# A change to a kernel

A Trainium2 kernel in raw Bass. Each change is traced through the code before it is run; then its result is given, and at the end why.

## The inputs

From the reference program:

~~~python
kernel_name = 'mk_perceiver_d1_seqx_r2_c8b27d'
~~~

The reference program's inputs, by name, type and shape:

~~~text
x: float32 [1, 512, 512]
ctx_1024: float32 [1, 8192, 512]
fside_BxSxS2_0: float32 [1, 512, 8192]
L0_xattn_Wq: float32 [512, 512]
L0_xattn_bq: float32 [512]
L0_xattn_Wk: float32 [512, 512]
L0_xattn_bk: float32 [512]
L0_xattn_Wv: float32 [512, 512]
L0_xattn_bv: float32 [512]
L0_xattn_beta_risk: float32 []
L0_xattn_beta_prio: float32 []
L0_xattn_beta_impl: float32 []
L0_attn_W_qkv: float32 [1536, 512]
L0_attn_b_qkv: float32 [1536]
L0_ffn_gate_w: float32 [8, 512]
L0_ffn_experts_gate_up: float32 [8, 1408, 512]
L0_ffn_experts_down: float32 [8, 512, 704]
L0_ffn_shared_gate_w: float32 [1408, 512]
L0_ffn_shared_up_w: float32 [1408, 512]
L0_ffn_shared_down_w: float32 [512, 1408]
L0_ffn_shared_expert_gate_w: float32 [1, 512]
~~~

## The kernel

This version passes the check below. Parts that the changes do not touch are left out, as marked.

~~~python
import itertools
from contextlib import ExitStack
import concourse.bass as bass
from concourse import mybir
F32 = mybir.dt.float32
F32R = mybir.dt.float32r
ALU = mybir.AluOpType
ACT = mybir.ActivationFunctionType
AX_X = mybir.AxisListType.X
P = 128
D = 512
S = 512
T = 8192
KC = D // P
ST = S // P
# ... lines 16 to 19 left out
SH = 11
LEAD = 8
CH = 3
WIDE = (256, 256, 192)
HALF = NI - 5 * P
MORE = 7
NU = E + MORE
RAW = 6
EPS = 1e-5
SCALE = float(D) ** -0.5
NEG = -1.0e30
HL = 3
LATE = 4 * KC
LATE_FROM = 16
EARLY = 48
KEY = 6
GROUP = 4
AHEAD = 2
WARM = 8
WARM3 = (1, 3)
R2 = 4
# ... lines 41 to 46 stand in the diff
    with ExitStack() as scope:
        KB = 1024
        base = 16512
        def at(name, shape, dt, kb):
            return nc.alloc_sbuf_tensor_at(name, shape, dt, offset=base + int(kb * KB))
        def sem(name):
            return scope.enter_context(nc.semaphore(name))
# ... lines 54 to 62 left out
        mv = at("mv", [P, ST, 2], F32, 10.25)
        std = at("std", [P, ST], F32, 10.3125)
        rstd = at("rstd", [P, ST], F32, 10.34375)
        beta = at("beta", [P, 1], F32, 10.375)
        mcol = at("mcol", [P, ST], F32, 10.40625)
        nbias = at("nbias", [P, ST], F32, 10.4375)
        rowsum = at("rowsum", [P, ST], F32, 10.46875)
        rinv = at("rinv", [P, ST], F32, 10.5)
        betas = at("betas", [P, 3], F32, 10.53125)
        lg = at("lg", [P, ST, E + 1], F32, 10.5625)
# ... lines 73 to 79 stand in the diff
        first_row = at("first_row", [P, E], F32, 11.84375)
        extra_row = at("extra_row", [P, E], F32, 11.875)
        home_s = at("home_s", [P, 1], mybir.dt.int32, 11.90625)
        gate_col = at("gate_col", [P, ST], F32, 10.90625)
        mcol_hi = at("mcol_hi", [P, ST], F32R, 10.9375)
        mcol_lo = at("mcol_lo", [P, ST], F32R, 10.96875)
        qk_hi = at("qk_hi", [P, KC, S], F32R, 12)
# ... lines 87 to 95 left out
        d_hi = [at(f"d_hi{s}", [P, 2, D], F32R, kb) for s, kb in enumerate((64, 12))]
        d_lo = [at(f"d_lo{s}", [P, 2, D], F32R, kb) for s, kb in enumerate((20, 24))]
        p32 = [at(f"p32{s}", [P, 2, S], F32, kb) for s, kb in enumerate((32, 40))]
        p_hi = [at(f"p_hi{s}", [P, 2, S], F32R, kb) for s, kb in enumerate((36, 44))]
        p_lo = [at(f"p_lo{s}", [P, 2, S], F32R, kb) for s, kb in enumerate((16, 68))]
# ... lines 101 to 146 left out
        bqkv_b = at("bqkv_b", [P, D], F32, 198)
        w_hi = [at(f"w_hi{s}", [P, 3, D], F32R, kb) for s, kb in enumerate((160, 24, 36))]
        w_lo = [at(f"w_lo{s}", [P, 3, D], F32R, kb) for s, kb in enumerate((166, 30, 42))]
        h_hi = at("h_hi", [P, 2, S], F32R, 48)
        h_lo = at("h_lo", [P, 2, S], F32R, 52)
        gated = at("gated", [P, 2, S], F32, 56)
        hid32 = at("hid32", [P, 2, S], F32, 60)
# ... lines 154 to 169 stand in the diff
        hid_e = at("hid_e", [P, CH, 2 * P], F32, 60)
        hh_e = at("hh_e", [P, CH, 2 * P], F32R, 48)
        hl_e = at("hl_e", [P, CH, 2 * P], F32R, 52)
        cmp_gt = at("cmp_gt", [P, ST, E * E], F32, 64)
        cmp_ge = at("cmp_ge", [P, ST, E * E], F32, 65)
        slot_row = at("slot_row", [P, P], F32, 68)
        chosen = at("chosen", [P, 2, ST, E], F32, 68.5)
# ... lines 177 to 181 left out
        token_col = at("token_col", [P, ST], F32, 71)
# ... lines 183 to 185 left out
        extra_from = at("extra_from", [P, E], F32, 151.3125)
        rank_of = at("rank_of", [P, CH, E], F32, 151.34375)
        hot_e = at("hot_e", [P, MORE, E], F32, 151.4375)
        which32 = at("which32", [P, MORE], F32, 151.65625)
        which = at("which", [P, MORE], mybir.dt.int32, 151.6875)
        last_expert = at("last_expert", [P, 1], mybir.dt.int32, 11.625)
        last32 = at("last32", [P, 1], F32, 11.65625)
# ... lines 193 to 201 stand in the diff
        ones16 = at("ones16", [P, P], mybir.dt.bfloat16, 204.25)
        taken16 = at("taken16", [P, ST, E], mybir.dt.bfloat16, 204.5)
# ... lines 204 to 213 stand in the diff
        def gate_bank(n):
            return (n + (n >= LEAD)) % 2
        key_loaded = sem("key_loaded")
        weights_loaded = [sem(f"weights_loaded{k}") for k in range(KC)]
        wv_loaded, wqkv_loaded, bqkv_loaded, out_stored = sem("wv_loaded"), sem("wqkv_loaded"), sem("bqkv_loaded"), sem("out_stored")
        x_loaded = [sem(f"x_loaded{st}") for st in range(ST)]
        ring1_full = [sem(f"ring1_full{s}") for s in range(U)]
        ring2_full = [sem(f"ring2_full{s}") for s in range(R2)]
        raw_full = [sem(f"raw_full{s}") for s in range(RAW)]
# ... lines 223 to 241 left out
        sum_psum, cT_even, cT_odd, o_psum = sem("sum_psum"), sem("cT_even"), sem("cT_odd"), sem("o_psum")
        sum_read = sem("sum_read")
        qkv_psum, qk2_ready, v_ready = sem("qkv_psum"), sem("qk2_ready"), sem("v_ready")
        qk2_lo_ready, v_hi_ready, v_lo_ready, pT_lo_ready = sem("qk2_lo_ready"), sem("v_hi_ready"), sem("v_lo_ready"), sem("pT_lo_ready")
        scale_ready, logitT_psum, lgT_ready = sem("scale_ready"), sem("logitT_psum"), sem("lgT_ready")
        sc_psum, nbias_ready, probs_ready, pT_psum, pT_ready, y_psum = sem("sc_psum"), sem("nbias_ready"), sem("probs_ready"), sem("pT_psum"), sem("pT_ready"), sem("y_psum")
        logit_psum, logit_ready, gexp_ready = sem("logit_psum"), sem("logit_ready"), sem("gexp_ready")
# ... lines 249 to 255 stand in the diff
        dn_last_ready = sem("dn_last_ready")
        y_ready, y_stored = sem("y_ready"), sem("y_stored")
        met_loaded = [sem(f"met_loaded{st}") for st in range(ST)]
        turned_psum, xg_hi_ready, xg_lo_ready = sem("turned_psum"), sem("xg_hi_ready"), sem("xg_lo_ready")
        home_ready = sem("home_ready")
        up_psum, silu_e_done, prod_e_done, hT_psum, hh_ready, hl_ready = sem("up_psum"), sem("silu_e_done"), sem("prod_e_done"), sem("hT_psum"), sem("hh_ready"), sem("hl_ready")
        y_psum_e, out_psum, added, met_added = sem("y_psum_e"), sem("out_psum"), sem("added"), sem("met_added")
        down_hi_ready, down_lo_ready = sem("down_hi_ready"), sem("down_lo_ready")
# ... lines 264 to 270 left out
        def _(sp):
# ... lines 272 to 288 left out
            sp.dma_start(betas[:, :], betas_in.to_broadcast([P, 3])).then_inc(key_loaded, 16)
            sp.dma_start(bv_b[:, :], bv_in.to_broadcast([P, D])).then_inc(late_small, 16)
            sp.dma_start(gate[:, :, :], gate_in).then_inc(late_small, 16)
            def load_first(s):
                sp.dma_start(ring1[:, s, :, :], stream1[s]).then_inc(ring1_full[s], 16)
            sp.dma_start(bq_b[:, :], bq_in.to_broadcast([P, D])).then_inc(bias_parts, 16)
            sp.dma_start(wk_t[:, :, :], wk_t_in).then_inc(bias_parts, 16)
            for s in range(U):
                sp.dma_start(ring1[:, s, :, :], stream1[s]).then_inc(ring1_full[s], 16)
            def refill1(first, last):
                with sp.Fori(first, last) as g:
# ... lines 300 to 312 stand in the diff
            refill1(1, 3)
            sp.wait_ge(bias_terms, KC + 1)
            sp.dma_start(key_bias_row.rearrange("o (p k) -> p (o k)", p=P), bk_wq[:, :]).then_inc(key_loaded, 16)
            refill1(3, 4)
            sp.wait_ge(key_loaded, 80)
            sp.dma_start(bk_row[:, :], key_bias_row.to_broadcast([P, D])).then_inc(key_loaded, 16)
            refill1(4, 8)
# ... lines 320 to 322 left out
            def refill2(first, last):
                with sp.Fori(first, last) as g:
# ... lines 325 to 335 left out
            for n in range(RAW):
# ... lines 337 to 340 left out
                sp.dma_start(raw_u[c][:, :, :], up_in[expert_ * 2 + c] if c < 2 else up_last_in[expert_]).then_inc(up_full[c], 16)
            def load_down(u, expert_, c, first=False):
                if not first:
                    if c < 2:
                        sp.wait_ge(dn_lo_ready, u * 2 + (c + 1 - 2))
                    else:
                        sp.wait_ge(dn_last_ready, u)
# ... lines 348 to 361 stand in the diff
            sp.wait_ge(qkv_psum, ST + 2 * KC)
            for c in range(CH):
                load_up(0, 0, c, first=True)
            for c in range(CH):
                load_down(0, 0, c, first=True)
            for n in range(RAW, SH):
                sp.wait_ge(down_lo_ready, n - RAW + 1)
                sp.dma_start(raw[:, n % RAW, :, :], shared_in[n]).then_inc(raw_full[n % RAW], 16)
# ... lines 370 to 377 stand in the diff
            extra = sp.value_load(more[0:1, 0:1], min_val=0, max_val=MORE)
            for m in range(MORE):
                with sp.If(extra > m):
                    before_ = E - 1 if m == 0 else sp.value_load(which[0:1, m - 1:m], min_val=0, max_val=E - 1)
                    load_unit(E + m, sp.value_load(which[0:1, m:m + 1], min_val=0, max_val=E - 1), before_)
            load_down(extra + (E - 1), sp.value_load(last_expert[0:1, 0:1], min_val=0, max_val=E - 1), 2)
            sp.wait_ge(y_stored, (extra + E) * 16)
# ... lines 385 to 388 left out
            for st in range(0, ST, 2):
                sp.wait_ge(added, ST + st + 1)
                sp.dma_start(out[st * P:(st + 1) * P, :], x[:, st, :]).then_inc(out_stored, 16)
            sp.wait_ge(added, ST + 5)
# ... lines 393 to 395 left out
        def _(pool):
# ... lines 397 to 413 left out
            pool.memset(blank[:, :], 0.0).then_inc(consts_ready, 1)
# ... lines 415 to 439 left out
            def low_parts(n, slot, w_slot_):
                pool.wait_ge(whi_ready, n + 1)
                pool.tensor_tensor(w_lo[w_slot_][:, 0:2, :], raw[:, slot, 0:2, :], w_hi[w_slot_][:, 0:2, :].bitcast(F32),
                                   ALU.subtract).then_inc(wlo_ready, 1)
                pool.wait_ge(down_hi_ready, n + 1)
                pool.tensor_tensor(w_lo[w_slot_][:, 2, :], raw[:, slot, 2, :], w_hi[w_slot_][:, 2, :].bitcast(F32),
                                   ALU.subtract).then_inc(down_lo_ready, 1)
            low_parts(0, 0, 0)
            pool.wait_ge(y_psum, ST)
            pool.iota(slot_row[:, :], pattern=[[1, P]], base=0, channel_multiplier=0,
# ... lines 450 to 508 stand in the diff
            act.dma_start(wq[:, 0, P:D], wq_in[:, 0, P:D]).then_inc(query_rest_loaded, 16)
            for k in range(1, 3):
                act.dma_start(wk[:, k, :], wk_in[:, k, :]).then_inc(weights_loaded[k], 16)
            def root(n, i, st):
                act.wait_ge(var_ready, (n - 1) * ST + i + 1)
                act.activation(std[:, st:st + 1], mv[:, st, 1:2], ACT.Sqrt, bias=eps[:, :]).then_inc(std_ready, 1)
            def evacuate_lnT(n, i, st, to, bank):
                cut = slice(st * P, (st + 1) * P)
                act.wait_ge(lnT_psum, (n - 1) * ST + i + 1)
                turned = ps[:, bank + st, :].rearrange("p (k c) -> p k c", k=KC)
# ... lines 519 to 522 left out
            def normal(n, i, st):
                act.wait_ge(scale_ready, (n - 1) * ST + i + 1 - (2 if n > 1 else 0) - (1 if n == 3 and i >= 2 else 0))
                to = ln_a[:, st, :] if n == 1 else ln[:, st, :] if n == 2 else rows_n[:, st, 0:D]
# ... lines 526 to 576 left out
            def probabilities(g, s):
                act.wait_ge(summed, g * R2 + (s + 1))
                act.wait_ge(shifted, g * R2 + (s + 1))
                act.activation(p32[s % 2][:, :, :], att[:, bass.ds((g * R2 + s) * 2, 2), :], ACT.Exp).then_inc(exp_done, 1)
# ... lines 581 to 587 left out
            def shift_rows(n, to, bank):
                act.wait_ge(maxb_psum, n)
                act.activation(to[:, :], ps[:, bank, :], ACT.Copy).then_inc(shift_ready, 1)
# ... lines 591 to 639 left out
            act.dma_start(bqkv_b[:, :], bqkv_in.to_broadcast([P, D])).then_inc(bqkv_loaded, 16)
# ... lines 641 to 662 left out
            def shared_sides_high(n):
                slot, w = n % RAW, n % HL
                act.wait_ge(down_done, n + (1 - HL + CREDIT))
                act.wait_ge(raw_full[slot], 16 * (n // RAW + 1))
                act.activation(w_hi[w][:, 0:2, :], raw[:, slot, 0:2, :], ACT.Copy).then_inc(whi_ready, 1)
            def shared_down_high(n):
                slot, w = n % RAW, n % HL
                act.activation(w_hi[w][:, 2, :], raw[:, slot, 2, :], ACT.Copy).then_inc(down_hi_ready, 1)
            def silu(n):
                act.wait_ge(g_psum, n + 1)
                act.wait_ge(prod_done, n + (1 - 2 + CREDIT))
                act.activation(gated[:, n % 2, :], ps[:, gate_bank(n), :], ACT.Silu).then_inc(silu_done, 1)
            def up_high(u, c):
                act.wait_ge(up_full[c], u * 16 + 16)
                act.activation(wu_hi[c][:, :, :], raw_u[c][:, :, :], ACT.Copy).then_inc(up_hi_ready, 1)
# ... lines 678 to 680 left out
            def silu_e(u, c):
                act.wait_ge(up_psum, u * CH + (c + 1))
                act.activation(gated_e[:, c, 0:WIDE[c]], ps[:, c % 2, 0:WIDE[c]], ACT.Silu).then_inc(silu_e_done, 1)
# ... lines 684 to 686 left out
            def keep(u, first=False):
# ... lines 688 to 690 left out
                act.activation(y_out[:, :], ps[:, 2, :], ACT.Copy).then_inc(y_ready, 1)
            def gathered_high(u, bank=6):
                act.wait_ge(turned_psum, u + 1)
                act.activation(xg_hi[:, :, :].rearrange("p k c -> p (k c)"), ps[:, bank, :],
                               ACT.Copy).then_inc(xg_hi_ready, 1)
            def unit(u, first=False, second=False, last=False):
                silu_e(u, 0)
                down_high(u, 1)
                if not first:
# ... lines 700 to 705 stand in the diff
                    act.wait_ge(y_psum_e, u * CH)
                down_high(u, 2)
                silu_e(u, 2)
                hidden_high(u, 1)
                if not last:
                    gathered_high(u + 1)
                    up_high(u + 1, 1)
                    hidden_high(u, 2)
                    up_high(u + 1, 2)
# ... lines 715 to 718 left out
            shared_sides_high(0)
            shared_down_high(0)
            for n, i in enumerate(DOWN):
# ... lines 722 to 726 left out
            shared_sides_high(1)
            evacuate_pT(ST - 2, DOWN[ST - 2])
            shared_down_high(1)
# ... lines 730 to 737 left out
                normal(3, n, DOWN[n])
            for n in range(2, ST):
                evacuate_lnT(3, n, DOWN[n], l_hi, 4)
            act.wait_ge(logitT_psum, 1)
            act.activation(lgT[0:2 * (E + 1), :], ps[0:2 * (E + 1), 7, :], ACT.Copy).then_inc(lgT_ready, 1)
            act.wait_ge(logit_ready, 1)
            act.activation(ex[:, :, 0:E], lg[:, :, 0:E], ACT.Exp).then_inc(gexp_ready, 1)
# ... lines 745 to 771 stand in the diff
                silu(n)
            act.wait_ge(added, ST + 2)
            act.dma_start(out[P:2 * P, :], x[:, 1, :]).then_inc(out_stored, 16)
            act.wait_ge(added, ST + 4)
            act.dma_start(out[3 * P:S, 0:D // 2], x[:, 3, 0:D // 2]).then_inc(out_stored, 16)
        @block.tensor
        def _(pe):
# ... lines 779 to 781 left out
            def turn_ln(n, i, st, src, bank):
                pe.wait_ge(ln_ready, (n - 1) * ST + i + 1)
                for k in range(KC):
                    mm = pe.transpose(ps[:, bank + st, k * P:(k + 1) * P], src[:, st, k * P:(k + 1) * P],
                                      ident[:, :])
                mm.then_inc(lnT_psum, 1)
            def product(bank, width, lhs, rhs, terms):
                for k in range(terms):
                    mm = pe.matmul(ps[:, bank, 0:width], lhs(k), rhs(k), start=(k == 0), stop=(k == terms - 1))
                return mm
            def split_product(bank, width, lhs, rhs, terms, term_ready=None):
                for k in range(terms):
# ... lines 794 to 796 left out
                    pe.matmul(ps[:, bank, 0:width], lh, rh, start=(k == 0), stop=False)
                    pe.matmul(ps[:, bank, 0:width], lh, rl, start=False, stop=False)
                    mm = pe.matmul(ps[:, bank, 0:width], ll, rh, start=False, stop=(k == terms - 1))
# ... lines 800 to 802 left out
            def keep_warm(n, bank):
                for _ in range(n):
                    pe.matmul(ps[:, bank, 0:P], ones[:, :], ones[:, :], start=True, stop=True)
# ... lines 806 to 901 left out
            def turn_maximum(tiles, bank):
                pe.wait_ge(max_done, tiles + 1)
                for q in range(ST):
                    mm = pe.transpose(ps[:, bank, q * P:(q + 1) * P], runmax[:, q * P:(q + 1) * P], ident[:, :])
# ... lines 906 to 912 left out
            def spread_late():
                pe.wait_ge(diag_ready, 2)
                pe.wait_ge(consts_ready, 5)
                for q in range(ST):
                    to = ps[:, 1, q * P:(q + 1) * P]
                    pe.matmul(to, mcol_hi[:, q:q + 1].to_broadcast([P, P]), ident_r[:, :], start=True, stop=False)
                    mm = pe.matmul(to, mcol_lo[:, q:q + 1].to_broadcast([P, P]), ident_r[:, :], start=False, stop=True)
# ... lines 920 to 1021 left out
            for n, i in enumerate(DOWN):
# ... lines 1023 to 1037 left out
            for n, i in enumerate(DOWN):
# ... lines 1039 to 1043 left out
            def side_high(n, part, bank, cols, opening):
                for k in range(KC):
                    for w in (w_hi, w_lo):
                        pe.matmul(ps[:, bank, cols], w[n][:, part, k * P:(k + 1) * P], l_hi[:, k, cols],
                                  start=(opening and k == 0 and w is w_hi), stop=False, skip_group_check=True)
            def side_begun(n, part, bank):
# ... lines 1050 to 1052 left out
                side_high(n, part, bank, first_half, True)
            def side_ended(n, part, bank, done):
                side_high(n, part, bank, second_half, False)
                for k in range(KC):
                    mm = pe.matmul(ps[:, bank, :], w_hi[n][:, part, k * P:(k + 1) * P], l_lo[:, k, :],
                                   start=False, stop=(k == KC - 1), skip_group_check=True)
                mm.then_inc(done, 1)
            turn_ln(3, 0, DOWN[0], rows_n, 4)
            keep_warm(WARM3[0], 0)
            turn_ln(3, 1, DOWN[1], rows_n, 4)
# ... lines 1063 to 1065 left out
            turn_ln(3, 2, DOWN[2], rows_n, 4)
            side_begun(1, 0, 1)
            turn_ln(3, 3, DOWN[3], rows_n, 4)
# ... lines 1069 to 1088 left out
            def side_shared(n, part, bank, done):
                split_product(bank, S, lambda k: tuple(w[n % HL][:, part, k * P:(k + 1) * P] for w in (w_hi, w_lo)),
                              lambda k: both(l_hi, l_lo, k, 0, S), KC).then_inc(done, 1)
            def up_shared(n, kept=None):
                wait_split(n)
                side_shared(n, 0, gate_bank(n), g_psum)
                if kept is not None:
                    pe.wait_ge(y_ready, kept + 1)
                side_shared(n, 1, 2 + gate_bank(n), u_psum)
            def down_shared(n):
                pe.wait_ge(h_ready, n + 1)
                pe.wait_ge(down_hi_ready, n + 1)
                pe.wait_ge(down_lo_ready, n + 1)
                for st in range(ST):
                    hi, lo = (h[:, n % 2, st * P:(st + 1) * P] for h in (h_hi, h_lo))
                    for a, b in ((hi, w_hi), (hi, w_lo), (lo, w_hi)):
                        mm = pe.matmul(ps[:, 4 + st, :], a, b[n % HL][:, 2, :],
                                       start=(n in (0, LEAD) and a is hi and b is w_hi), stop=False, skip_group_check=True)
                    if n == SH - 1:
                        mm.then_inc(out_psum, 1)
                if n < SH - 1:
                    mm.then_inc(down_done, 1)
            def up(u, c):
                pe.wait_ge(xg_lo_ready, u + 1)
                pe.wait_ge(up_lo_ready, u * CH + (c + 1))
                out_ = ps[:, c % 2, 0:2 * WIDE[c]]
                for k in range(KC):
                    pe.matmul(out_, xg_hi[:, k, :], wu_hi[c][:, k, :], start=(k == 0), stop=False)
                    pe.matmul(out_, xg_hi[:, k, :], wu_lo[c][:, k, :], start=False, stop=False)
                    mm = pe.matmul(out_, xg_lo[:, k, :], wu_hi[c][:, k, :], start=False, stop=(k == KC - 1))
# ... lines 1119 to 1125 left out
            def down(u, c):
# ... lines 1127 to 1131 left out
                for t in range(2 if c < 2 else 1):
                    hi, lo = (h[:, c, t * P:(t + 1) * P] for h in (hh_e, hl_e))
                    for i, (a, b) in enumerate(((hi, wd_hi), (hi, wd_lo), (lo, wd_hi))):
# ... lines 1135 to 1139 left out
            def turn_gathered(u, bank=6):
                pe.wait_ge(xg_full, u * 16 + 16)
                for k in range(KC):
                    mm = pe.transpose(ps[:, bank, k * P:(k + 1) * P], xgn[:, k * P:(k + 1) * P], ident[:, :])
                mm.then_inc(turned_psum, 1)
            def unit(u, first=False, last=False):
                if not first:
                    pe.wait_ge(prod_e_done, u * CH)
                up(u, 0)
# ... lines 1149 to 1157 stand in the diff
                turn_hidden(u, 1)
                if not first:
                    pe.wait_ge(y_ready, u)
                down(u, 0)
                turn_hidden(u, 2)
                down(u, 1)
            def count_places():
# ... lines 1165 to 1180 left out
            for n in range(LEAD):
                if 1 <= n < LEAD - 1:
                    up_shared(n + 1)
                if n == LEAD - 2:
                    pe.wait_ge(prod_done, LEAD - 1 + CREDIT)
                    turn_gathered(0, bank=gate_bank(n))
                down_shared(n)
            unit(0, first=True)
            pe.wait_ge(more_ready, 1)
            final = pe.value_load(more[0:1, 0:1], min_val=0, max_val=MORE) + (E - 1)
            with pe.Fori(1, final) as e:
                unit(e)
            unit(final, last=True)
            wait_split(LEAD)
            side_shared(LEAD, 0, gate_bank(LEAD), g_psum)
            down(final, 2)
            side_shared(LEAD, 1, 2 + gate_bank(LEAD), u_psum)
            for n in range(LEAD, SH):
                if n < SH - 1:
                    up_shared(n + 1, kept=final if n == LEAD else None)
                down_shared(n)
        @block.vector
        def _(dve):
# ... lines 1204 to 1208 left out
            def moments(st):
                step(dve.bn_stats(stats[:, st, :], x[:, st, :]))
                dve.bn_aggr(mv[:, st, :], stats[:, st, :]).then_inc(var_ready, 1)
# ... lines 1212 to 1215 left out
            def low_lnT(n, i, st, hi, lo, bank):
                cut = slice(st * P, (st + 1) * P)
                dve.wait_ge(lnT_ready, (n - 1) * ST + i + 1)
                turned = ps[:, bank + st, :].rearrange("p (k c) -> p k c", k=KC)
                dve.tensor_tensor(lo[:, :, cut], turned, hi[:, :, cut].bitcast(F32),
                                  ALU.subtract).then_inc(lnT_lo_ready, 1)
            def scales(n, i, st):
                dve.wait_ge(std_ready, (n - 1) * ST + i + 1)
                step(dve.reciprocal(rstd[:, st:st + 1], std[:, st:st + 1]))
                dve.tensor_scalar(nmr[:, st:st + 1], mv[:, st, 0:1], rstd[:, st:st + 1], -1.0, ALU.mult,
                                  ALU.mult).then_inc(scale_ready, 1)
            def normalize(st):
                dve.wait_ge(std_ready, st + 1)
                step(dve.reciprocal(rstd[:, st:st + 1], std[:, st:st + 1]))
                dve.tensor_scalar(ln_a[:, st, :], x[:, st, :], mv[:, st, 0:1], rstd[:, st:st + 1],
# ... lines 1231 to 1301 left out
            def shift_columns(n, bank):
                dve.wait_ge(maxT_psum, n)
                step(dve.tensor_reduce(mcol[:, :], ps[:, bank, :].rearrange("p (q c) -> p q c", q=ST), AX_X, ALU.max))
                step(dve.tensor_tensor(rowsum[:, :], mcol[:, :], nbias[:, :], ALU.add))
                step(dve.tensor_tensor(mcol[:, :], nbias[:, :], rowsum[:, :], ALU.subtract))
            def diagonal(to, of):
                return dve.tensor_tensor(to[:, :, :], ident[:, :].unsqueeze(1).to_broadcast([P, ST, P]),
                                         of.unsqueeze(2).to_broadcast([P, ST, P]), ALU.mult)
# ... lines 1310 to 1314 left out
            def shift_pair(rows, by):
                dve.tensor_tensor(rows, rows, by[:, :].unsqueeze(1).to_broadcast([P, 2, S]),
# ... lines 1317 to 1393 left out
            dve.tensor_tensor(expsum[:, :, :], expsum[:, :, :], factor[:, :].unsqueeze(1).to_broadcast([P, 2, S]),
# ... lines 1395 to 1406 left out
            with dve.Fori(2, LATE_FROM // R2) as g:
                for s in range(R2):
                    lows(g, s)
                    shift_pair(att[:, bass.ds((g * R2 + (s + AHEAD)) * 2, 2), :], shift_b)
            with dve.Fori(LATE_FROM // R2, CT // 2 // R2 - 1) as g:
                for s in range(R2):
                    lows(g, s)
                    shift_pair(att[:, bass.ds((g * R2 + (s + AHEAD)) * 2, 2), :], shift_b)
# ... lines 1415 to 1485 left out
            for n, i in enumerate(DOWN):
# ... lines 1487 to 1500 left out
            self_attended(0, DOWN[0])
            moments(DOWN[0])
            turned_low(2, DOWN[2])
            scales(3, 0, DOWN[0])
            self_attended(1, DOWN[1])
            moments(DOWN[1])
            turned_low(3, DOWN[3])
# ... lines 1508 to 1514 stand in the diff
            self_attended(3, DOWN[3])
            scales(3, 2, DOWN[2])
            moments(DOWN[3])
            scales(3, 3, DOWN[3])
            for n in range(ST):
                low_lnT(3, n, DOWN[n], l_hi, l_lo, 4)
            dve.wait_ge(logit_psum, 1)
# ... lines 1522 to 1526 left out
            step(dve.tensor_tensor(le, le, mcol[:, :].unsqueeze(2).to_broadcast([P, ST, E]), ALU.subtract))
            dve.sem_inc(logit_ready, 1)
            other = le.unsqueeze(2).to_broadcast([P, ST, E, E])
            own = le.unsqueeze(3).to_broadcast([P, ST, E, E])
# ... lines 1531 to 1534 left out
            step(dve.tensor_tensor(cmp_ge[:, :, :], cmp_ge[:, :, :],
                                   lower[:, :].unsqueeze(1).to_broadcast([P, ST, E * E]), ALU.mult))
# ... lines 1537 to 1539 left out
            def hidden(n):
                p = n % 2
                up_ = ps[:, 2 + gate_bank(n), :]
# ... lines 1543 to 1550 left out
            def token_weights():
# ... lines 1552 to 1556 left out
                step(dve.tensor_tensor(wn[:, :, 0:E], ex[:, :, 0:E], rinv[:, :].unsqueeze(2).to_broadcast([P, ST, E]),
                                       ALU.mult))
            def extra_units():
                dve.wait_ge(iota_ready, 2)
                for b in range(CH):
                    ins = dve.tensor_scalar(over[:, b, :], counts[:, ST * E:(ST + 1) * E], float((b + 1) * P), None, ALU.is_gt)
                step(ins)
                step(dve.tensor_reduce(extra_of[:, :], over[:, :, :].rearrange("p b e -> p e b"), AX_X, ALU.add))
                step(dve.tensor_reduce(most[:, :], extra_of[:, :], AX_X, ALU.add))
                earlier = cmp_gt[:, 0, :].rearrange("p (e j) -> p e j", j=E)
                low = lower[:, :].rearrange("p (e j) -> p e j", j=E)
                step(dve.tensor_tensor(earlier, low, extra_of[:, :].unsqueeze(1).to_broadcast([P, E, E]), ALU.mult))
                step(dve.tensor_reduce(extra_from[:, :], earlier, AX_X, ALU.add))
            def further_units():
                dve.tensor_copy(more[:, :], most[:, :])
                step(dve.tensor_tensor(rank_of[:, :, :], extra_from[:, :].unsqueeze(1).to_broadcast([P, CH, E]),
                                       slot_row[:, 0:CH].unsqueeze(2).to_broadcast([P, CH, E]), ALU.add))
                for m in range(MORE):
                    ins = dve.scalar_tensor_tensor(out=hot[:, m, :, :], in0=rank_of[:, :, :], scalar=float(m),
# ... lines 1576 to 1578 left out
                step(dve.tensor_tensor(which_e[:, :, :], hot_e[:, :, :],
                                       slot_row[:, 0:E].unsqueeze(1).to_broadcast([P, MORE, E]), ALU.mult))
                step(dve.tensor_reduce(which32[:, :], which_e[:, :, :], AX_X, ALU.add))
                step(dve.tensor_copy(which[:, :], which32[:, :]))
                dve.tensor_scalar(no_more[:, :], most[:, :], 0.0, float(E - 1), ALU.is_equal, ALU.mult)
                step(dve.tensor_scalar(last_m[:, :], most[:, :], 1.0, None, ALU.subtract))
# ... lines 1585 to 1588 left out
                dve.sem_inc(more_ready, 1)
            def slot_rows():
                in_unit = counts[:, 0:ST * E].rearrange("p (t e) -> p t e", e=E)
                dve.tensor_scalar(first_row[:, :], slot_row[:, 0:E], float(P), None, ALU.mult)
                dve.tensor_scalar(extra_row[:, :], extra_from[:, :], float(P), float(P * (E - 1)), ALU.mult, ALU.add)
                step(dve.tensor_scalar(in_extra[:, :, :], in_unit, float(P), None, ALU.is_ge))
                step(dve.tensor_tensor(extra_row[:, :], extra_row[:, :], first_row[:, :], ALU.subtract))
                dve.tensor_tensor(row_by[:, :, :], in_unit, first_row[:, :].unsqueeze(1).to_broadcast([P, ST, E]), ALU.add)
                step(dve.tensor_tensor(in_extra[:, :, :], in_extra[:, :, :],
                                       extra_row[:, :].unsqueeze(1).to_broadcast([P, ST, E]), ALU.mult))
                step(dve.tensor_tensor(row_by[:, :, :], row_by[:, :, :], in_extra[:, :, :], ALU.add))
                for c in range(2):
                    dve.scalar_tensor_tensor(out=carried[:, c, :, :], in0=rank[:, :, :], scalar=float(c),
                                             in1=wn[:, :, :], op0=ALU.is_equal, op1=ALU.mult)
                    ins = dve.scalar_tensor_tensor(out=chosen[:, c, :, :], in0=rank[:, :, :], scalar=float(c),
                                                   in1=row_by[:, :, :], op0=ALU.is_equal, op1=ALU.mult)
                step(ins)
# ... lines 1606 to 1614 stand in the diff
                                  ALU.subtract).then_inc(up_lo_ready, 1)
            def up_low_half(u, c, second):
                k = slice(KC // 2, KC) if second else slice(0, KC // 2)
                if not second:
                    dve.wait_ge(up_hi_ready, u * CH + (c + 1))
                ins = dve.tensor_tensor(wu_lo[c][:, k, :], raw_u[c][:, k, :], wu_hi[c][:, k, :].bitcast(F32), ALU.subtract)
                if second:
# ... lines 1622 to 1626 left out
            def gathered_low(u, bank=6):
                dve.wait_ge(xg_hi_ready, u + 1)
                dve.tensor_tensor(xg_lo[:, :, :].rearrange("p k c -> p (k c)"), ps[:, bank, :],
                                  xg_hi[:, :, :].bitcast(F32).rearrange("p k c -> p (k c)"),
                                  ALU.subtract).then_inc(xg_lo_ready, 1)
            def product_e(u, c):
                dve.wait_ge(silu_e_done, u * CH + (c + 1))
                w = WIDE[c]
# ... lines 1635 to 1648 left out
            def add_met(st):
                dve.wait_ge(met_loaded[st], 32)
                for c in range(2):
                    if c:
                        dve.wait_ge(met_added, 2 * st + 1)
                    dve.scalar_tensor_tensor(out=x[:, st, :], in0=met[:, c, st, :], scalar=weight_of[:, c, st:st + 1],
                                             in1=x[:, st, :], op0=ALU.mult, op1=ALU.add).then_inc(met_added, 1)
            def add_shared(st, part=slice(0, D)):
                dve.scalar_tensor_tensor(out=x[:, st, part], in0=ps[:, 4 + st, part], scalar=gate_col[:, st:st + 1],
                                         in1=x[:, st, part], op0=ALU.mult, op1=ALU.add).then_inc(added, 1)
# ... lines 1659 to 1665 stand in the diff
                if not last:
                    up_low_half(u + 1, 0, False)
                product_e(u, 1)
                hidden_low(u, 0)
                if not last:
                    up_low_half(u + 1, 0, True)
                product_e(u, 2)
                hidden_low(u, 1)
                if not last:
# ... lines 1675 to 1678 left out
                    up_low(u + 1, 2)
# ... lines 1680 to 1682 left out
            for n in range(LEAD):
                hidden(n)
                if n == 0:
                    dve.wait_ge(place_psum, 1)
                    step(dve.tensor_copy(counts[:, :], ps[:, 5, 0:(ST + 1) * E]))
                    dve.sem_inc(counts_read, 1)
                    token_weights()
                if n == 1:
                    extra_units()
                if n == 2:
# ... lines 1693 to 1704 stand in the diff
            final = dve.value_load(more[0:1, 0:1], min_val=0, max_val=MORE) + (E - 1)
            with dve.Fori(1, final) as e:
                unit(e)
            unit(final, last=True)
            hidden(LEAD)
            hidden(LEAD + 1)
            for st in range(ST):
                add_met(st)
            hidden(SH - 1)
# ... lines 1714 to 1718 left out
def kernel(x, ctx_1024, fside_BxSxS2_0, L0_xattn_Wq, L0_xattn_bq, L0_xattn_Wk, L0_xattn_bk, L0_xattn_Wv, L0_xattn_bv,
# ... lines 1720 to 1743 left out
    up = np.stack([sides(0, WIDE[0]), sides(WIDE[0], WIDE[1])], axis=1)
    down = np.concatenate([dn, dn[:, 5 * P:]], axis=1).reshape(E, CH, 2, P, D).transpose(0, 1, 3, 2, 4)
    b_qkv = np.asarray(L0_attn_b_qkv)
    given = {
# ... lines 1748 to 1761 left out
        "up_in": up.reshape(2 * E, P, KC, 2 * WIDE[0]),
        "up_last_in": sides(2 * WIDE[0], WIDE[2]),
# ... lines 1764 to 1772 left out
    args = {name: nc.dram_tensor(name, a.shape, mybir.dt.from_np(a.dtype), kind="ExternalInput").ap()
            for name, a in given.items()}
    result = nc.dram_tensor("result", (S, D), F32, kind="ExternalOutput").ap()
# ... lines 1776 to 1778 left out
~~~

## The check

Each version is built for the chip and then run in the instruction-level simulator with its race detector on. The run must end, and the outputs must be finite and agree with the reference within bounds. A version can fail by a data race, a semaphore race, a deadlock, NaN or inf, wrong values, a read of memory that it has not written, or a refusal by the build. The simulator fills memory that was never written with NaN and refuses most reads of bytes that still belong to an earlier tile. The race detector takes semaphore waits and drains, with what follows from them, as order. Queue order serves between TensorE's matmuls and transposes, except in the row-tile case below; on another engine it does not order a compute instruction's write after an earlier compute instruction's read, whatever the distance. It also counts as data races, when nothing orders them, two engines on one PSUM bank and 32-partition quadrant, reads included; two matmuls from different row tiles of one tiling mode into one bank and quadrant; and two Pool instructions in which different Q7 cores both read or both write the same 16 partitions, the cores being counted from each operand's start partition. A wait on an engine's compute instruction covers its earlier compute instructions. Most reads of SBUF or PSUM bytes last written under another tensor's name are refused, padding included.

## Change 1, to the kernel above

~~~diff
--- before.py
+++ after.py
@@ -41,6 +41,7 @@
 DOWN = tuple(reversed(range(ST)))
 SB = 4
 CREDIT = 3
+ROW = D + 16
 def perceiver_layer(nc, x_in, stream1, ctx_in, wq_in, wk_in, wq_t_in, wk_t_in, bq_in, bk_in, wv_in, wqkv_in, gate_in, shared_in, up_in,
                     up_last_in, down_in,
                     cols_in, bv_in, bqkv_in, betas_in, out):
@@ -73,7 +74,7 @@
         ex = at("ex", [P, ST, E + 1], F32, 10.75)
         wn = at("wn", [P, ST, E], F32, 11)
         rank = at("rank", [P, ST, E], F32, 11.25)
-        info_all = at("info_all", [P, NU, 2], F32, 11.5)
+        home_all = at("home_all", [P, NU], F32, 11.5)
         row32 = at("row32", [P, 2, ST], F32, 11.75)
         row_of = at("row_of", [P, 2, ST], mybir.dt.int32, 11.78125)
         weight_of = at("weight_of", [P, 2, ST], F32, 11.8125)
@@ -154,16 +155,16 @@
         raw = at("raw", [P, RAW, 3, D], F32, 72)
         raw_u = [at(f"raw_u{c}", [P, KC, 2 * WIDE[c]], F32, kb) for c, kb in enumerate((108, 116, 124))]
         raw_d = [at(f"raw_d{c}", [P, 2, D], F32, kb) for c, kb in enumerate((130, 134, 138))]
-        wu_hi = [at(f"wu_hi{c}", [P, KC, 2 * WIDE[c]], F32R, kb) for c, kb in enumerate((142, 72, 90))]
-        wu_lo = [at(f"wu_lo{c}", [P, KC, 2 * WIDE[c]], F32R, kb) for c, kb in enumerate((198, 80, 102))]
+        wu_hi = [at(f"wu_hi{c}", [P, KC, 2 * WIDE[c]], F32R, kb) for c, kb in enumerate((142, 64, 102))]
+        wu_lo = [at(f"wu_lo{c}", [P, KC, 2 * WIDE[c]], F32R, kb) for c, kb in enumerate((198, 72, 84))]
         wd_hi = [at(f"wd_hi{c}", [P, 2, D], F32R, kb) for c, kb in enumerate((152, 156, 16))]
         wd_lo = [at(f"wd_lo{c}", [P, 2, D], F32R, kb) for c, kb in enumerate((176, 12, 20))]
-        rows_n = at("rows_n", [P, ST, D], F32, 152)
-        xgn = at("xgn", [P, D], F32, 174)
-        y_out = at("y_out", [P, D], F32, 172)
+        rows_n = at("rows_n", [P, ST, ROW], F32, 151.75)
+        xgn = at("xgn", [P, D + 1], F32, 172)
+        y_out = at("y_out", [P, D], F32, 82)
         met = at("met", [P, 2, ST, D], F32, 108)
         xg_hi = at("xg_hi", [P, KC, P], F32R, 180)
-        xg_lo = at("xg_lo", [P, KC, P], F32R, 88)
+        xg_lo = at("xg_lo", [P, KC, P], F32R, 80)
         l_hi = at("l_hi", [P, KC, S], F32R, 182)
         l_lo = at("l_lo", [P, KC, S], F32R, 190)
         gated_e = at("gated_e", [P, CH, 2 * P], F32, 56)
@@ -193,9 +194,8 @@
         last_m = at("last_m", [P, 1], F32, 11.6875)
         no_more = at("no_more", [P, 1], F32, 11.71875)
         last_hot = at("last_hot", [P, MORE], F32, 69.46875)
-        pairs = at("pairs", [P, ST, 2, 2], F32, 151.84375)
-        most = at("most", [P, 1], F32, 151.75)
-        more = at("more", [P, 1], mybir.dt.int32, 151.78125)
+        most = at("most", [P, 1], F32, 11.5625)
+        more = at("more", [P, 1], mybir.dt.int32, 11.59375)
         gate_parts = at("gate_parts", [P, KC, 2 * (E + 1)], F32R, 200)
         lgT = at("lgT", [P, S], F32, 202)
         before = at("before", [P, P], mybir.dt.bfloat16, 204)
@@ -204,10 +204,9 @@
         nmr = at("nmr", [P, ST], F32, 204.75)
         blank = at("blank", [P, D // 2], F32, 206)
         ones_r = at("ones_r", [P, P], F32R, 207)
-        slots = nc.dram_tensor("slots", (NU * P + 1, D), F32, kind="Internal").ap()
+        slots = nc.dram_tensor("slots", (NU * P, ROW), F32, kind="Internal").ap()
         home = nc.dram_tensor("home", (2 * S + 1, D), F32, kind="Internal").ap()
         key_bias_row = nc.dram_tensor("key_bias_row", (1, D), F32, kind="Internal").ap()
-        slot_info = nc.dram_tensor("slot_info", (NU * P, 2), F32, kind="Internal").ap()
         ps = scope.enter_context(nc.psum_tensor("ps", [P, 8, 512], F32))
         def turned_hidden(c):
             return ps[:, 3 + c, 0:2 * P]
@@ -249,7 +248,7 @@
         taken_ready, place_psum, counts_read = sem("taken_ready"), sem("place_psum"), sem("counts_read")
         iota_ready, more_ready = sem("iota_ready"), sem("more_ready")
         cleared, rows_ready, xg_full = sem("cleared"), sem("rows_ready"), sem("xg_full")
-        rows_out, info_out, info_full = sem("rows_out"), sem("info_out"), sem("info_full")
+        rows_out, second_homes, home_kept = sem("rows_out"), sem("second_homes"), sem("home_kept")
         up_full = [sem(f"up_full{c}") for c in range(CH)]
         dn_full = [sem(f"dn_full{c}") for c in range(CH)]
         up_hi_ready, up_lo_ready, dn_hi_ready, dn_lo_ready = sem("up_hi_ready"), sem("up_lo_ready"), sem("dn_hi_ready"), sem("dn_lo_ready")
@@ -300,13 +299,10 @@
                     for s in range(U):
                         sp.wait_ge(att_ready, g * U + (s - U + 1 + SB))
                         sp.dma_start(ring1[:, s, :, :], stream1[g * U + s]).then_inc(ring1_full[s], 16)
-                    sp.dma_start(slots[bass.ds(g * P - P, P), :].rearrange("p (h c) -> p h c", h=2),
-                                 blank[:, :].unsqueeze(1).to_broadcast([P, 2, D // 2])).then_inc(cleared, 16)
+                    sp.dma_start(slots[bass.ds(g * P - P, P), :].rearrange("p (h c) -> p h c", h=3),
+                                 blank[:, 0:ROW // 3].unsqueeze(1).to_broadcast([P, 3, ROW // 3])).then_inc(cleared, 16)
             assert NU == CT // U - 1
             sp.wait_ge(consts_ready, 3)
-            sp.dma_start(slot_info.rearrange("(p r) c -> p (r c)", p=P), blank[:, 0:2 * NU]).then_inc(cleared, 16)
-            sp.dma_start(slots[NU * P:NU * P + 1, :].rearrange("p (h c) -> p h c", h=2),
-                         blank[0:1, :].unsqueeze(1).to_broadcast([1, 2, D // 2])).then_inc(cleared, 16)
             sp.wait_ge(key_loaded, 32)
             sp.dma_start(wq_t[:, :, :], wq_t_in).then_inc(key_loaded, 16)
             sp.dma_start(bk_b[:, :], bk_in.to_broadcast([P, D])).then_inc(key_loaded, 16)
@@ -348,14 +344,18 @@
                 sp.dma_start(raw_d[c][:, :, :], down_in[expert_ * CH + c]).then_inc(dn_full[c], 16)
             def load_rows(u, first=False):
                 if not first:
+                    sp.wait_ge(home_kept, u)
                     sp.wait_ge(turned_psum, u)
-                sp.dma_start(xgn[:, :], slots[bass.ds(u * P, P), :]).then_inc(xg_full, 16)
+                sp.dma_start(xgn[:, :], slots[bass.ds(u * P, P), 0:D + 1]).then_inc(xg_full, 16)
             def load_unit(u, expert_, expert_before, second=False):
-                load_rows(u)
+                if not second:
+                    load_rows(u)
                 load_up(u, expert_, 0)
                 if not second:
                     load_down(u - 1, expert_before, 2)
                 load_up(u, expert_, 1)
+                if second:
+                    load_rows(u)
                 load_up(u, expert_, 2)
                 load_down(u, expert_, 0)
                 load_down(u, expert_, 1)
@@ -370,8 +370,6 @@
             sp.wait_ge(rows_out, 16 * 2 * ST)
             load_rows(0, first=True)
             load_unit(1, 1, 0, second=True)
-            sp.wait_ge(info_out, 16 * 2 * ST)
-            sp.dma_start(info_all[:, :, :], slot_info.rearrange("(u p) c -> p u c", p=P)).then_inc(info_full, 16)
             with sp.Fori(2, E) as e:
                 load_unit(e, e, e - 1)
             sp.wait_ge(more_ready, 1)
@@ -450,59 +448,61 @@
                       allow_small_or_imprecise_dtypes=True).then_inc(iota_ready, 1)
             pool.iota(token_col[:, :], pattern=[[P, ST]], base=1, channel_multiplier=1,
                       allow_small_or_imprecise_dtypes=True).then_inc(iota_ready, 1)
-            def scatter_rows(first, last):
-                for c, st in itertools.islice(itertools.product(range(2), range(ST)), first, last):
+            def scatter_rows(c, first, last):
+                for st in range(first, last):
                     pool.indirect_dma_start(slots, bass.IndirectOffsetOnAxis(row_of[:, c, st:st + 1], 0),
                                             rows_n[:, st, :], None).then_inc(rows_out, 16)
-            def scatter_info(first, last):
-                for c, st in itertools.islice(itertools.product(range(2), range(ST)), first, last):
-                    pool.indirect_dma_start(slot_info, bass.IndirectOffsetOnAxis(row_of[:, c, st:st + 1], 0),
-                                            pairs[:, st, c, :], None).then_inc(info_out, 16)
             def down_last_low(u, last=False):
                 pool.wait_ge(dn_hi_ready, u * CH + CH)
                 if not last:
                     pool.wait_ge(up_lo_ready, u * CH + (CH + 1))
                 pool.tensor_tensor(wd_lo[2][:, :, :], raw_d[2][:, :, :], wd_hi[2][:, :, :].bitcast(F32),
                                    ALU.subtract).then_inc(dn_last_ready, 1)
-            for n in range(1, LEAD + 2):
+            for n in range(1, LEAD + 1):
                 if n == 2:
                     pool.wait_ge(h_ready, 1)
                 low_parts(n, n % RAW, n % HL)
                 if n == 4:
-                    pool.wait_ge(cleared, 16 * (NU + 2))
+                    pool.wait_ge(cleared, 16 * NU)
                     pool.wait_ge(rows_ready, 1)
-                    scatter_rows(0, 3)
+                    scatter_rows(0, 0, 3)
                 if n == 5:
-                    scatter_rows(3, 6)
+                    scatter_rows(0, 3, ST)
                 if n == 6:
-                    scatter_rows(6, 8)
-                if n == 8:
-                    scatter_info(0, 3)
-                if n == 9:
-                    scatter_info(3, 6)
-            down_last_low(0)
-            scatter_info(6, 8)
-            low_parts(SH - 1, (SH - 1) % RAW, (SH - 1) % HL)
+                    pool.wait_ge(rows_out, 16 * ST)
+                    pool.tensor_scalar(rows_n[:, :, D], rows_n[:, :, D], float(S), None, ALU.add).then_inc(second_homes, 1)
+                    pool.wait_ge(second_homes, 1)
+                    scatter_rows(1, 0, ST)
+            def keep_home(u):
+                pool.wait_ge(xg_full, u * 16 + 16)
+                pool.tensor_copy(home_all[:, bass.ds(u, 1)], xgn[:, D:D + 1]).then_inc(home_kept, 1)
             def send_home(u, first=False):
                 if not first:
                     pool.wait_ge(y_stored, u * 16)
-                pool.tensor_copy(home_s[:, :], info_all[:, bass.ds(u, 1), 0]).then_inc(home_ready, 1)
+                pool.wait_ge(home_kept, u + 1)
+                pool.tensor_copy(home_s[:, :], home_all[:, bass.ds(u, 1)]).then_inc(home_ready, 1)
                 pool.wait_ge(y_ready, u + 1)
                 pool.wait_ge(home_ready, u + 1)
                 pool.tensor_tensor(blank[:, 0:1], blank[:, 0:1], blank[:, 1:2], ALU.add)
                 pool.indirect_dma_start(home, bass.IndirectOffsetOnAxis(home_s[:, :], 0),
                                         y_out[:, :], None).then_inc(y_stored, 16)
+            keep_home(0)
+            keep_home(1)
+            down_last_low(0)
             pool.wait_ge(more_ready, 1)
             final = pool.value_load(more[0:1, 0:1], min_val=0, max_val=MORE) + (E - 1)
-            pool.wait_ge(info_full, 16)
             send_home(0, first=True)
+            keep_home(2)
             down_last_low(1)
             with pool.Fori(2, final) as e:
                 send_home(e - 1)
+                keep_home(e + 1)
                 down_last_low(e)
             send_home(final - 1)
             down_last_low(final, last=True)
+            low_parts(LEAD + 1, (LEAD + 1) % RAW, (LEAD + 1) % HL)
             send_home(final)
+            low_parts(SH - 1, (SH - 1) % RAW, (SH - 1) % HL)
         @block.scalar
         def _(act):
             act.dma_start(wk[:, 0, key_half[1]], wk_in[:, 0, key_half[1]]).then_inc(weights_loaded[0], 16)
@@ -700,6 +700,9 @@
                     keep(u - 1, first=second)
                 if not last:
                     up_high(u + 1, 0)
+                else:
+                    shared_sides_high(LEAD + 1)
+                    shared_down_high(LEAD + 1)
                 silu_e(u, 1)
                 hidden_high(u, 0)
                 if not first:
@@ -745,27 +748,28 @@
             act.activation(ex[:, :, E], lg[:, :, E], ACT.Exp, scale=-1.0).then_inc(gexp_ready, 1)
             for n in range(LEAD):
                 silu(n)
-                shared_sides_high(n + 2)
-                shared_down_high(n + 2)
+                if n + 2 <= LEAD:
+                    shared_sides_high(n + 2)
+                    shared_down_high(n + 2)
+                if n == LEAD - 4:
+                    up_high(0, 0)
+                if n == LEAD - 3:
+                    act.wait_ge(more_ready, 1)
+                    up_high(0, 1)
                 if n == LEAD - 2:
-                    up_high(0, 0)
-                if n == LEAD - 1:
-                    act.wait_ge(down_lo_ready, 8)
-                    up_high(0, 1)
-            gathered_high(0, bank=gate_bank(LEAD - 2))
-            act.wait_ge(down_lo_ready, 10)
-            up_high(0, 2)
+                    act.wait_ge(down_lo_ready, RAW)
+                    up_high(0, 2)
             act.wait_ge(rows_out, 16 * 2 * ST)
             down_high(0, 0)
+            gathered_high(0, bank=gate_bank(LEAD - 2))
             unit(0, first=True)
-            shared_sides_high(SH - 1)
-            shared_down_high(SH - 1)
-            act.wait_ge(more_ready, 1)
             unit(1, second=True)
             final = act.value_load(more[0:1, 0:1], min_val=0, max_val=MORE) + (E - 1)
             with act.Fori(2, final) as e:
                 unit(e)
             unit(final, last=True)
+            shared_sides_high(SH - 1)
+            shared_down_high(SH - 1)
             silu(LEAD)
             keep(final)
             for n in range(LEAD + 1, SH):
@@ -1149,9 +1153,11 @@
                 if not first:
                     down(u - 1, 2)
                 if first:
-                    pe.wait_ge(added, ST)
+                    pe.wait_ge(added, 1)
                 if not last:
                     turn_gathered(u + 1)
+                if first:
+                    pe.wait_ge(added, ST)
                 up(u, 1)
                 turn_hidden(u, 0)
                 up(u, 2)
@@ -1508,7 +1514,7 @@
             dve.wait_ge(std_ready, 2 * ST + 2)
             step(dve.reciprocal(rstd[:, DOWN[1]:DOWN[1] + 1], std[:, DOWN[1]:DOWN[1] + 1]))
             dve.wait_ge(ln_ready, 2 * ST + 1)
-            dve.tensor_scalar(rows_n[:, DOWN[1], :], x[:, DOWN[1], :], mv[:, DOWN[1], 0:1],
+            dve.tensor_scalar(rows_n[:, DOWN[1], 0:D], x[:, DOWN[1], :], mv[:, DOWN[1], 0:1],
                               rstd[:, DOWN[1]:DOWN[1] + 1], ALU.subtract, ALU.mult).then_inc(ln_ready, 1)
             self_attended(2, DOWN[2])
             moments(DOWN[2])
@@ -1606,9 +1612,7 @@
                 dve.tensor_reduce(weight_of[:, :, :], carried[:, :, :, :], AX_X, ALU.add)
                 step(dve.tensor_reduce(row32[:, :, :], chosen[:, :, :, :], AX_X, ALU.add))
                 step(dve.tensor_copy(row_of[:, :, :], row32[:, :, :]))
-                for c in range(2):
-                    dve.tensor_scalar(pairs[:, :, c, 0], token_col[:, :], float(c * S), None, ALU.add)
-                dve.tensor_copy(pairs[:, :, :, 1], weight_of[:, :, :].rearrange("p c t -> p t c")).then_inc(rows_ready, 1)
+                dve.tensor_copy(rows_n[:, :, D], token_col[:, :]).then_inc(rows_ready, 1)
             def up_low(u, c):
                 dve.wait_ge(up_hi_ready, u * CH + (c + 1))
                 dve.tensor_tensor(wu_lo[c][:, :, :], raw_u[c][:, :, :], wu_hi[c][:, :, :].bitcast(F32),
@@ -1659,7 +1663,7 @@
             def unit(u, first=False, last=False):
                 if first:
                     dve.wait_ge(down_done, LEAD + CREDIT)
-                    for st in range(ST):
+                    for st in (2, 0, 1, 3):
                         add_shared(st)
                 product_e(u, 0)
                 down_low(u, 1)
@@ -1693,12 +1697,13 @@
                     slot_rows()
                 if n == 3:
                     further_units()
+                if n == LEAD - 3:
+                    up_low(0, 0)
                 if n == LEAD - 2:
-                    up_low(0, 0)
-                if n == LEAD - 1:
-                    dve.wait_ge(down_lo_ready, 9)
+                    dve.wait_ge(down_lo_ready, 8)
                     up_low(0, 1)
             gathered_low(0, bank=gate_bank(LEAD - 2))
+            dve.wait_ge(down_lo_ready, LEAD + 1)
             up_low(0, 2)
             down_low(0, 0)
             unit(0, first=True)
~~~

### Trace

1. The hunks, in order.
- `ROW = D + 16` = 528.
- `info_all` becomes `home_all` [P, 15] at 11.5.
- `wu_hi`, `wu_lo`, `rows_n`, `xgn`, `y_out` and `xg_lo` move; `rows_n` widens to [P, 4, 528], `xgn` to 513 columns.
- `pairs` goes; `most` and `more` move to 11.5625 and 11.59375.
- `slots` is (1920, 528); `slot_info` goes.
- Semaphores `info_out`, `info_full` give way to `second_homes`, `home_kept`.
- SP: clearing is three 176-column pieces, the two extra clears go, `load_rows` waits on `home_kept`, and unit 1 loads its rows later.
- Pool: scatter of rows only, an add on column D, `keep_home`, and later `low_parts(9)` and `low_parts(10)`.
- ACT: `up_high(0, c)` moves earlier, the shared halves 9 and 10 later.
- PE: `added` 1 before `turn_gathered(1)`, `added` 4 before `up`.
- DVE: `rows_n[:, DOWN[1], 0:D]`, `rows_n[:, :, D]` written from `token_col`, `add_shared` order 2, 0, 1, 3, and `up_low` moved.

2. Small addresses. `home_all` is 60 bytes, 11.5 to 11.5586 KiB; `most` at 11.5625, `more` at 11.59375, `last_expert` at 11.625. These are disjoint. `which` ends at 151.6875 KiB + 28 bytes, below 151.75. The tenants at left-out lines 183 to 185 are not printed.

3. Large addresses. `rows_n` takes 4*528*4 = 8448 bytes, 151.75 to exactly 160, where `w_hi0` begins. `xgn` takes 2052 bytes from 172, ending just past 174, below `wd_lo0` at 176. The side buffers are `wu_hi1` 64-72, `wu_lo1` 72-80, `xg_lo` 80-82, `y_out` 82-84, `wu_lo2` 84-90, `wu_hi2` 102-108. They do not meet one another.

4. Do they meet live `raw` slots? Slots are 6 KiB from 72.
- `wu_lo1` covers slots 0 and 1, last used by n = 6 and 7; DVE waits `down_lo_ready` 8.
- `wu_lo2` is slot 2, last used by n = 8; DVE waits `LEAD + 1` = 9.
- `wu_hi2` is slot 5, n = 5; ACT waits `RAW` = 6.
- n = 9 and 10 sit in slots 3 and 4, 90-102, which nothing new covers.

`low_parts` itself waits `down_hi_ready`, so ACT's reads of those slots are included. `wu_hi1` covers `slot_row`, `chosen` and `token_col`; ACT waits `more_ready`, raised at the end of `further_units` (n == 3), after `slot_rows` (n == 2). Ordered.

5. Does the new order deadlock? `home_kept` u is met by Pool's `keep_home(u-1)`. Pool runs `keep_home(0)` and `keep_home(1)`; the second needs `xg_full` 32, so `load_rows(1)`, which needs `home_kept` 1 and `turned_psum` 1. PE turns unit 0 at n = 6. Before that load SP runs `load_up(1, 1, 0)` and `load_up(1, 1, 1)`, whose wait lines are left out; their likely producers `up_low(0, 0)` and `up_low(0, 1)` run at n = 5 and 6. `up_low(0, 2)` needs `down_lo_ready` 9, and Pool's loop to `LEAD` = 8 gives nine. A middle trip e = 3: `send_home(2)`, `keep_home(4)`, `down_last_low(3)`; row load 4 needs `home_kept` 4, i.e. `keep_home(3)` from trip 2. The last: e = final-1 keeps `final`. The counts match.

6. The late halves. `shared_sides_high(9)` waits `down_done` 9 + (1 - 3 + 3) = 10; with the credit of three, seven real completions, n = 0 to 6, free `w` slot 0. n = 10 needs eight, and `down_shared(7)` precedes the units. Pool's `send_home(final)` between the two `low_parts` waits for `keep(final)`, which ACT issues after `silu(LEAD)`, fed by weights n = 8. No cycle in the printed lines.

7. PSUM bank 6. `turn_gathered(1)` writes bank 6 after `added` 1. The first `add_shared` is st = 2, reading bank 4 + 2 = 6, so the collision that the Trainium skill's PSUM page warns of for one bank and quadrant is excluded. Banks 4, 5 and 7 are read before `added` 4, which PE awaits before `up(0, 1)` and `turn_hidden`.

8. The Pool add. `rows_n[:, :, D]` is SBUF, legal on Pool. `pool.wait_ge(rows_out, 16 * ST)` lets the four c = 0 scatters finish reading, and `second_homes` precedes the c = 1 scatters. Closed. `row_of` needs no extra row: the old `slot_info` had only NU*P rows under the same indices. The clear of 528 = 3*176 columns by 128 rows over 15 trips gives `cleared` 16*15, the awaited value.

9. Who writes all that the scatter reads? The source is `rows_n[:, st, :]`, now 528 columns of each row. Writers:
- ACT `normal(3, ...)`: `rows_n[:, st, 0:D]`, columns 0 to 511.
- DVE: `rows_n[:, DOWN[1], 0:D]`, columns 0 to 511; the edit narrowed the `:` that would have meant all 528.
- DVE `rows_n[:, :, D]`, column 512, and Pool's add on that same column.

Columns 513 to 527 have no printed writer. Could a left-out line fill them? Those lines are untouched, and before the edit `rows_n` had only 512 columns; only a whole-tile write spelled with `:` could reach further, and both printed row producers name their columns. For st = 0 the bytes in question are 151.75 KiB + 2052 to + 2112.

10. Does anything excuse the read? The destination row of `slots` is 528 wide, so the DMA really moves the padding. `load_rows` takes only `0:D + 1`, so values would never be spoiled, but the check refuses most reads of bytes never written, or last written under another name, padding included. Zeroing `slots` concerns the DRAM side only.

11. When is it met? At n = 4 Pool passes `cleared` 240 and `rows_ready` 1, then issues `scatter_rows(0, 0, 3)`, st = 0 first. This does not depend on schedule or data. `xgn` and the later units come after it.

12. Weighing. The address moves, counts and banks close in the printed lines. The forecast is refusal of the first row scatter, on the fifteen padding columns of `rows_n` that nothing writes. The residual doubt is an unseen whole-tile fill.

Verdict before the run: it reads memory that it has not written, or goes out of bounds (chance of passing: 8 in 100).

### Result

The version read memory that it had not written, or went out of bounds.

~~~text
RuntimeError: Attempt to read data for sbuf tensor rows_n_177 (id: 134) accessed memory that's potentially conflicting with
  - late_l_131 (line 52, 
~~~

## Trying a fix

Step 9 found this: the read of `rows_n_177` (id 134) is likely the row scatter's, over unwritten columns 513 to 527. `late_l_131` (line 52) would be an earlier tenant there; the message is cut after it. A repair must write the padding before `rows_ready`.

~~~diff
--- before.py
+++ after.py
@@ -1613,4 +1613,5 @@
                 step(dve.tensor_reduce(row32[:, :, :], chosen[:, :, :, :], AX_X, ALU.add))
                 step(dve.tensor_copy(row_of[:, :, :], row32[:, :, :]))
+                dve.memset(rows_n[:, :, D + 1:ROW], 0.0)
                 dve.tensor_copy(rows_n[:, :, D], token_col[:, :]).then_inc(rows_ready, 1)
             def up_low(u, c):
~~~

The memset gives all four rows their fifteen padding columns. `rows_ready` is raised by the next Vector instruction, so Pool's wait covers it, and no semaphore count or address changes. It touches no column that PE transposes. The risks are an unseen reader of the old tenant not ordered before Vector here, and a second fault that the early stop hid in the moved buffers, the left-out load waits or the late shared halves. Chance of passing: 77 in 100.

The patched version passed the check.

The run confirms that the memset ends the refusal and that the check finds no second fault behind it; the patched version was not run on a chip. It only quiets the check: `load_rows` reads `0:D + 1`, so results stay the same. It costs one Vector instruction and gives up no part of the change. "A repair must write the padding before `rows_ready`" is too strong: Pool could write it after its wait on `rows_ready`.

## Why change 1 failed

The rule is the check's own: most reads of bytes never written, or last written under another tensor's name, are refused, padding included, and this scatter's read is among them. Before the change `rows_n` had only `D` columns, so its writers, whether they spelled `0:D` or `:`, filled all that `rows_n[:, st, :]` sends.

By the code only the checker objects: `load_rows` reads `slots[..., 0:D + 1]`, so the stale padding lands in DRAM columns never read back. That is not run on a chip.

The trace in hindsight. Steps 9 and 10 decided it, and both hold: the fifteen columns are unwritten, the scatter reads the whole row, and the padding is not exempt. Row 0's gap runs from byte 2052 to 2112, as stated.

The runs settle step 9's doubt about an unseen whole-tile fill: writing those columns was enough. Step 5 rested on left-out wait lines of `load_up`, and step 2 left unprinted neighbours open; the patched version keeps those lines and passes, so the check met no fault there.

To carry over. When a row is widened and a DMA or another instruction reads the whole row, match the columns written under that tensor's name against the columns read, even if the receiver ignores the padding.
